# A change to a kernel

A Trainium2 kernel in raw Bass. Each change is traced through the code before it is run; then its result is given, and at the end why.

## The inputs

The reference program's inputs, by name, type and shape:

~~~text
x: float32 [3125, 128]
src: int32 [100000]
dst: int32 [100000]
edge_type_4: int32 [100000]
edge_weight: float32 [100000]
L0_gnn_W1w: float32 [128, 128]
L0_gnn_W1b: float32 [128]
L0_gnn_U1w: float32 [128, 128]
L0_gnn_U1b: float32 [128]
L0_gnn_W2w: float32 [128, 128]
L0_gnn_W2b: float32 [128]
L0_gnn_U2w: float32 [128, 128]
L0_gnn_U2b: float32 [128]
L0_gnn_W3w: float32 [128, 128]
L0_gnn_W3b: float32 [128]
L0_gnn_U3w: float32 [128, 128]
L0_gnn_U3b: float32 [128]
L0_gnn_bn_g: float32 [128]
L0_gnn_bn_b: float32 [128]
L0_gnn_m_w0: float32 [128, 128]
L0_gnn_m_b0: float32 [128]
L0_gnn_m_bng: float32 [128]
L0_gnn_m_bnb: float32 [128]
L0_gnn_m_w1: float32 [128, 128]
L0_gnn_m_b1: float32 [128]
L1_gnn_W: float32 [4, 128, 128]
L1_gnn_attn_src: float32 [4, 4, 32]
L1_gnn_attn_dst: float32 [4, 4, 32]
L1_gnn_bias: float32 [128]
L1_gnn_ln_gamma: float32 [128]
L1_gnn_ln_beta: float32 [128]
L2_gnn_q_w: float32 [128, 128]
L2_gnn_q_b: float32 [128]
L2_gnn_k_w: float32 [128, 128]
L2_gnn_v_w: float32 [128, 128]
L2_gnn_out_w: float32 [128, 128]
L2_gnn_out_b: float32 [128]
L2_gnn_g1: float32 [128]
L2_gnn_b1: float32 [128]
L2_gnn_lin1_w: float32 [512, 128]
L2_gnn_lin1_b: float32 [512]
L2_gnn_lin2_w: float32 [128, 512]
L2_gnn_lin2_b: float32 [128]
L2_gnn_g2: float32 [128]
L2_gnn_b2: float32 [128]
L3_gnn_Wm: float32 [257, 128]
L3_gnn_bm: float32 [128]
L3_gnn_W1: float32 [256, 128]
L3_gnn_b1: float32 [128]
L3_gnn_W2: float32 [128, 128]
L3_gnn_b2: float32 [128]
~~~

## The kernel

This version passes the check below. Parts that the changes do not touch are left out, as marked.

~~~python
from contextlib import ExitStack, contextmanager
import concourse.bass as bass
from concourse import mybir
F32 = mybir.dt.float32
F16 = mybir.dt.float16
BF16 = mybir.dt.bfloat16
I32 = mybir.dt.int32
ALU = mybir.AluOpType
ACT = mybir.ActivationFunctionType
AX = mybir.AxisListType
P = 128
N, D, E = 3125, 128, 100000
# ... lines 13 to 15 left out
HALF = 14
BODY = 2 * HALF
# ... lines 18 to 40 left out
FOUND = 4
BATCH = FOUND * P
# ... lines 43 to 51 left out
HS = D + H1
ARENA = 35040
BIG = 1e30
# ... lines 55 to 73 left out
    eng.nop(nofuse=True)
# ... lines 75 to 85 left out
def allocate(nc, ctx):
# ... lines 87 to 118 left out
    m.edge_w = sb("edge_w", [P, D])
# ... lines 120 to 123 left out
    m.psum = ctx.enter_context(nc.psum_tensor("psum", [P, 8, 512], F32))
# ... lines 125 to 156 left out
def setup_phase(nc, m, I):
    with phase(nc, "setup_phase") as sem:
        A = Arena(m)
# ... lines 160 to 204 left out
        ps = m.psum
        WGROUPS = SLOTS // 4
        (S_DSTF, S_LOI, S_HII, S_LO, S_HI, S_PREV) = range(1, 7)
        with nc.Block() as block:
            @block.gpsimd
            def _(eng):
# ... lines 211 to 236 left out
                eng.memset(neutral[:, R1 - RH:R1 + D], -BIG).then_inc(const, 1)
# ... lines 238 to 269 left out
            def _(eng):
# ... lines 271 to 286 left out
                eng.dma_start(m.edge_w[:, :], I["L3_gnn_Wm"][2 * D, :].partition_broadcast(P)).then_inc(l_small, 16)
# ... lines 288 to 345 left out
            def _(eng):
# ... lines 347 to 399 left out
                step(eng.tensor_scalar(m.reset[:, :], m.keep[:, :], -1.0, BIG, ALU.add, ALU.mult))
# ... lines 401 to 413 left out
                for r in range(REL):
                    step(eng.tensor_scalar(m.other_rel[:, :, r], typf, float(r), -BIG, ALU.not_equal, ALU.mult))
# ... lines 416 to 418 left out
                step(eng.tensor_scalar(m.whole_neg[:, :], ps[:, 5, 0:P], -1.0, BIG, ALU.add, ALU.mult))
# ... lines 420 to 432 left out
def layer0_edges(nc, m, I):
    with phase(nc, "layer0_edges") as sem:
        A = Arena(m)
# ... lines 436 to 452 left out
        ps = m.psum
# ... lines 454 to 457 left out
        carried = sem("x_carried")
# ... lines 459 to 467 left out
        summed = sem("rows_summed")
# ... lines 469 to 476 left out
        with nc.Block() as block:
            @block.sync
            def _(eng):
# ... lines 480 to 486 left out
                with eng.Fori(0, TURNS - 1) as i:
                    hold(eng, carried, i * BODY + 2)
# ... lines 489 to 492 left out
                    hold(eng, carried, i * BODY + HALF + 2)
# ... lines 494 to 497 left out
                hold(eng, carried, (TURNS - 1) * BODY + 2)
# ... lines 499 to 526 left out
            def _(eng):
# ... lines 528 to 533 left out
                eng.engine_nop().then_inc(carried, 1)
# ... lines 535 to 559 left out
                def group(i, g, started):
# ... lines 561 to 563 left out
                    for s in grouped(g) + [placed(g)]:
                        j = s % HALF
                        prev = xr[h][:, j - 1, :] if j else xr[1 - h][:, HALF - 1, :]
                        eng.wait_ge(carried, i * BODY + s + 1)
                        eng.scalar_tensor_tensor(out=xr[h][:, j, :], in0=prev, scalar=keeps[:, s:s + 1], in1=xr[h][:, j, :],
                                                 op0=ALU.mult, op1=ALU.add).then_inc(carried, 1)
                    eng.wait_ge(keys_in[h], 16 * i + 16)
                    eng.wait_ge(summed, i * GROUPS + g + 1)
# ... lines 572 to 584 left out
                def turn(i, started):
                    eng.wait_ge(carried, i * BODY + 1)
# ... lines 587 to 612 left out
            def _(eng):
# ... lines 614 to 616 left out
                eng.nop().then_inc(summed, DEEP)
# ... lines 618 to 627 left out
                def turn(i, started):
                    for g in range(GROUPS):
# ... lines 630 to 634 left out
                        t.then_inc(summed, 1)
# ... lines 636 to 643 left out
            def _(eng):
# ... lines 645 to 647 left out
                def keep_rows(i, v):
                    i, v = (i - 1, v + GROUPS) if v < 0 else (i, v)
                    k = len(grouped(v))
                    eng.wait_ge(summed, i * GROUPS + v + 1 + DEEP)
# ... lines 652 to 656 left out
                def turn(i, started):
# ... lines 658 to 660 left out
                    for g in range(GROUPS):
                        h, q = g // PER_HALF, g // 2
                        eng.wait_ge(summed, i * GROUPS + g + 1)
                        for k, s in enumerate(grouped(g)):
                            eng.wait_ge(carried, i * BODY + s + 2)
                            eng.activation(xv[g % DEEP][:, k, 0:D], xr[h][:, s % HALF, :], ACT.Copy, scale=vals[:, s:s + 1]).then_inc(weighed, 1)
                        s = placed(g)
                        eng.wait_ge(carried, i * BODY + s + 2)
                        if g % 2 == 0:
                            eng.wait_ge(put, i * PLACED + g + 2)
                        eng.activation(xp[q][:, g % 2, :], xr[h][:, s % HALF, :], ACT.Copy, scale=vals[:, s:s + 1]).then_inc(weighed, 1)
# ... lines 672 to 685 left out
    def __init__(self, eng, sem, start=0):
        self.eng, self.sem, self.n = eng, sem, start
# ... lines 688 to 702 left out
def layer0_nodes(nc, m, I):
    with phase(nc, "layer0_nodes") as sem:
        A = Arena(m)
# ... lines 706 to 713 left out
        sd_b, scale, shift = A(1), A(1), A(1)
# ... lines 715 to 722 left out
        ps = m.psum
# ... lines 724 to 755 left out
        with nc.Block() as block:
# ... lines 757 to 845 left out
            def _(eng):
# ... lines 847 to 864 left out
                for k, (at, n) in enumerate(CHUNKS):
                    eng.activation(hT[:, at:at + n], oT[:, at:at + n], ACT.Relu, bias=shift, scale=scale).then_inc(h_made, 1)
# ... lines 867 to 872 left out
                for k, (at, n) in enumerate(CHUNKS):
                    eng.activation(h2T[:, at:at + n], gT[:, at:at + n], ACT.Relu, bias=shift, scale=scale).then_inc(h2_made, 1)
# ... lines 875 to 890 left out
            def _(eng):
# ... lines 892 to 913 left out
                def norm(var, root, scaled, g, b):
# ... lines 915 to 918 left out
                    v.then(eng.tensor_tensor(scale, sd_b, c(g), ALU.mult))
                    v.then(eng.tensor_tensor(sd_b, mv_b[:, 0:1], scale, ALU.mult))
# ... lines 921 to 965 left out
        self.before = before
# ... lines 967 to 970 left out
def maxima_step(eng, step, resets, e, fwd, top, gap):
# ... lines 972 to 976 left out
    if step == 1:
        return eng.tensor_tensor_scan(flat(fwd), resets[:, 0:n], flat(e), -BIG, ALU.add, ALU.max)
    if step == 2:
        return eng.tensor_tensor_scan(flat(top)[:, ::-1], resets[:, 1:n + 1][:, ::-1], flat(fwd)[:, ::-1], -BIG, ALU.add, ALU.max)
    return eng.scalar_tensor_tensor(out=gap, in0=top, scalar=FLOOR, in1=e, op0=ALU.max, op1=ALU.subtract)
# ... lines 982 to 987 left out
def layer1_edges(nc, m, I):
    with phase(nc, "layer1_edges") as sem:
        A = Arena(m)
# ... lines 991 to 995 left out
        feat = [A(HALF, HS) for _ in range(RING - 1)]
        W = HALF * HS
        feat.append(m.xT[:, 0:W].rearrange("p (t f) -> p t f", f=HS))
# ... lines 999 to 1015 left out
        scored, weighed, summed = sem("score_steps"), sem("weight_steps"), sem("sum_steps")
# ... lines 1017 to 1035 left out
        with nc.Block() as block:
            @block.sync
            def _(eng):
                for c in range(2):
                    eng.dma_start(ed_all[:, c * T // 2:(c + 1) * T // 2, :], lanes(m.seg_dst)[:, c * T // 2:(c + 1) * T // 2, :]).then_inc(ed_in[c], 16)
                with eng.Fori(0, LOOPS) as i:
                    for k in range(RING):
                        hold(eng, summed, sums_before(i, k) + SUMS1)
# ... lines 1044 to 1048 left out
            def _(eng):
                eng.indirect_dma_start(out=ed_first, out_offset=None, in_=m.dst1,
                                       in_offset=bass.IndirectOffsetOnAxis(ap=m.lane_first[:, 0:1], axis=0)).then_inc(ed_first_in, 16)
                with eng.Fori(0, LOOPS) as i:
                    for k in range(RING):
# ... lines 1054 to 1056 left out
                        for j in range(HALF):
                            eng.indirect_dma_start(out=feat[k][:, j, :], out_offset=None, in_=m.table1,
                                                   in_offset=bass.IndirectOffsetOnAxis(ap=idx[k][:, j:j + 1], axis=0)).then_inc(landed[k], 16)
            @block.scalar
            def _(eng):
# ... lines 1062 to 1078 left out
                def exponentials(i, k):
# ... lines 1080 to 1084 left out
                    eng.activation(ex[k % 2], gap[k % 2], ACT.Exp, scale=-1.0).then_inc(exped, 1)
                    stage_resets(*half(i, k + 2))
                def set_apart(i, k, ts):
                    for t in ts:
                        eng.wait_ge(summed, sums_before(i, k) - SUMS1 + OLD1 + t + 1)
                        for r in range(REL - (t < BY_DVE)):
                            eng.activation(apart[:, t, r * D:(r + 1) * D], feat[k][:, t, 0:D], ACT.Copy, scale=hot[k % 2][:, t, r:r + 1]).then_inc(masked, 1)
                def turn(i, last):
                    for k in range(RING):
# ... lines 1094 to 1099 left out
                        hold(eng, summed, sums_before(i, k))
# ... lines 1101 to 1107 left out
                eng.wait_ge(summed, sums_before(LOOPS, 0))
                fill(RING - 1)
            @block.vector
            def _(eng):
                f = Steps(eng, begun)
                for h in range(2):
                    f.put(eng.memset(resets[h], -BIG))
                    f.put(eng.memset(all_keeps[h], 0.0))
                    f.put(eng.memset(sums[h], 0.0))
                f.put(eng.memset(fwd, -BIG))
                f.put(eng.memset(top[RING - 1], -BIG))
# ... lines 1119 to 1121 left out
                eng.engine_nop().then_inc(summed, SUMS1)
# ... lines 1123 to 1137 left out
                def score(i, k, step):
                    now = e[:, :, 1:COLS]
                    eng.wait_ge(scored, SCORES1 * nth(i, k) + step + 1)
                    if step == 0:
                        eng.wait_ge(landed[k], 16 * HALF * (i + 1))
                        eng.wait_ge(marks, nth(i, k) + 1)
                        ins = eng.tensor_tensor(score4, feat[k][:, :, D:HS], ed[:, edges(i, k), :], ALU.add)
# ... lines 1145 to 1152 left out
                def weigh(i, k, step):
# ... lines 1154 to 1156 left out
                    elif step > 1:
                        eng.wait_ge(weighed, weighed_before(i, k) + step)
                        eng.wait_ge(hot_made, nth(i, k) + 1)
                        eng.tensor_tensor(apart[:, 0:BY_DVE, (REL - 1) * D:], feat[k][:, 0:BY_DVE, 0:D],
                                          hot[k % 2][:, 0:BY_DVE, REL - 1:REL].broadcast_to([P, BY_DVE, D]), ALU.mult).then_inc(weighed, 1)
                    else:
                        eng.wait_ge(weighed, weighed_before(i, k) + 1)
                        by_head = feat[k][:, :, 0:D].rearrange("p t (a d) -> p t a d", d=D1)
                        eng.tensor_tensor(by_head, by_head, spread(weight, 3, [P, HALF, H1, D1]), ALU.mult).then_inc(weighed, 1)
                def add_up(i, k, weighs=True, scores=True):
                    v = LoopSteps(eng, summed, sums_before(i, k))
# ... lines 1168 to 1205 left out
def carry_sums(nc, m, states, chunks, heads):
    with phase(nc, f"carry_sums_{heads}") as sem:
        A = Arena(m)
# ... lines 1209 to 1213 left out
        add = [A(2, P) for _ in range(C)]
# ... lines 1215 to 1218 left out
        ps = m.psum
# ... lines 1220 to 1228 left out
        with nc.Block() as block:
# ... lines 1230 to 1257 left out
            def _(eng):
                v = Steps(eng, vec)
                end = m.lane_end
                for c in range(C):
# ... lines 1262 to 1266 left out
                    v.put(eng.memset(run[c][:, 2, 0:1], -BIG))
                    v.wait()
                    eng.engine_nop().then_inc(wide_made, 1)
                for c in range(C):
                    eng.wait_ge(turned, c + 1)
                    v.then(eng.tensor_tensor_scan(run[c][:, 2, 1:P + 1], m.whole_neg[:, :], ps[:, c, 2 * P:3 * P], -BIG, ALU.add, ALU.max))
# ... lines 1273 to 1310 left out
def layer1_nodes(nc, m, I):
    with phase(nc, "layer1_nodes") as sem:
        A = Arena(m)
# ... lines 1314 to 1323 left out
        ps = m.psum
# ... lines 1325 to 1341 left out
        with nc.Block() as block:
# ... lines 1343 to 1413 left out
            def _(eng):
                v = Steps(eng, vec)
                scale = float(D2) ** -0.5
                v.put(eng.tensor_tensor(kept_in, m.xN[:, :, :], spread(r("L1_gnn_bias"), 1, [P, NB, D]), ALU.add))
                v.put(eng.tensor_tensor(shifted, m.xN[:, :, :], spread(r("L1_gnn_ln_beta"), 1, [P, NB, D]), ALU.add))
                v.put(eng.tensor_scalar(q_bias, r("L2_gnn_q_b"), scale, None, ALU.mult))
# ... lines 1420 to 1465 left out
                def queries(k):
                    b0, b1 = blocks(k)
                    eng.wait_ge(qkv_sum, k + 1)
                    eng.scalar_tensor_tensor(out=q2[:, b0:b1, :], in0=ps[:, 2 + k % 2, 0:CHUNKS[k][1]].rearrange("p (b f) -> p b f", f=D), scalar=scale,
# ... lines 1470 to 1474 left out
def layer2_edges(nc, m, I):
    with phase(nc, "layer2_edges") as sem:
        A = Arena(m)
# ... lines 1478 to 1493 left out
        carried = sem("queries_carried")
        scored, summed = sem("score_steps"), sem("sum_steps")
# ... lines 1496 to 1509 left out
        with nc.Block() as block:
            @block.sync
            def _(eng):
                def load(i, k):
                    eng.dma_start(q[k % RING], lanes(m.seg_rows)[:, edges(i, k), :]).then_inc(q_in[k % RING], 16)
                def turn(i, last):
                    for k in range(RING):
                        hold(eng, carried, carried_before(i, k) + 1)
                        if k == 0 or not last:
                            load(i, k + RING - 1)
                        hold(eng, summed, sums_before(i, k) + SUMS2)
# ... lines 1521 to 1540 left out
            def _(eng):
# ... lines 1542 to 1550 left out
                with eng.Fori(0, LOOPS) as i:
                    for k in range(RING):
# ... lines 1553 to 1556 left out
                        eng.activation(ex[h], gap[h], ACT.Exp, scale=-1.0).then_inc(exped, 1)
                        stage_marks(k, edges(i, k + 2))
                        hold(eng, summed, sums_before(i, k) - SUMS2 + OLD2)
# ... lines 1560 to 1565 left out
            def _(eng):
                f = Steps(eng, begun)
                for h in range(2):
                    f.put(eng.memset(resets[h], -BIG))
                f.put(eng.memset(fwd, -BIG))
                f.put(eng.memset(rows[1][:, HALF - 1, 0:MAX], 0.0))
                f.put(eng.memset(rows[1][:, HALF - 1, MAX:R2], -BIG))
# ... lines 1573 to 1576 left out
                eng.engine_nop().then_inc(carried, 1)
                eng.engine_nop().then_inc(scored, 1)
                eng.engine_nop().then_inc(summed, SUMS2)
# ... lines 1580 to 1582 left out
                def carry(i, k, j):
# ... lines 1584 to 1586 left out
                    eng.wait_ge(carried, carried_before(i, k) + j)
                    eng.scalar_tensor_tensor(out=q[k][:, j, :], in0=q[k][:, j - 1, :] if j else q[k - 1][:, HALF - 1, :],
                                             scalar=carry_keeps[k % 2][:, j:j + 1], in1=q[k][:, j, :], op0=ALU.mult, op1=ALU.add).then_inc(carried, 1)
                def score(i, k, step):
                    eng.wait_ge(scored, scores_before(i, k) + step)
                    if step == 0:
                        eng.wait_ge(landed[k], 16 * HALF * (i + 1))
                        eng.wait_ge(carried, carried_before(i, k) + HALF)
# ... lines 1595 to 1600 left out
                def add_up(i, k, scores=True, carries=True):
                    v = LoopSteps(eng, summed, sums_before(i, k))
# ... lines 1603 to 1636 left out
def layer2_nodes(nc, m, I):
    with phase(nc, "layer2_nodes") as sem:
        A = Arena(m)
# ... lines 1640 to 1652 left out
        sd_b, scale, shift = A(1), A(1), A(1)
# ... lines 1654 to 1656 left out
        ps = m.psum
# ... lines 1658 to 1678 left out
        with nc.Block() as block:
# ... lines 1680 to 1756 left out
            def _(eng):
# ... lines 1758 to 1769 left out
                for k, (at, n) in enumerate(CHUNKS):
                    eng.activation(bT[:, at:at + n], sT[:, at:at + n], ACT.Identity, bias=shift, scale=scale).then_inc(b_made, 1)
# ... lines 1772 to 1780 left out
                for k, (at, n) in enumerate(CHUNKS):
                    eng.activation(sT[:, at:at + n], sT[:, at:at + n], ACT.Identity, bias=shift, scale=scale).then_inc(b2_made, 1)
# ... lines 1783 to 1798 left out
            def _(eng):
# ... lines 1800 to 1809 left out
                    eng.wait_ge(state_in[k], 16 * (b1 - b0))
                    t = top[:, b0:b1, :]
                    v.then(eng.tensor_tensor(t, own[:, b0:b1, :], st[:, b0:b1, MAX:R2], ALU.max))
                    v.put(eng.tensor_tensor(ex4[:, 0, b0:b1, :], st[:, b0:b1, MAX:R2], t, ALU.subtract))
                    v.then(eng.tensor_tensor(ex4[:, 1, b0:b1, :], own[:, b0:b1, :], t, ALU.subtract))
                    eng.engine_nop().then_inc(expo, 1)
                def values(k):
                    b0, b1 = blocks(k)
                    d, a, own_values = den[:, b0:b1, :], aN[:, b0:b1, :], kvn[:, b0:b1, D:2 * D]
                    eng.wait_ge(exped, k + 1)
                    v.then(eng.tensor_tensor(d, st[:, b0:b1, SUM:MAX], ex4[:, 0, b0:b1, :], ALU.mult))
                    v.then(eng.tensor_tensor(d, d, ex4[:, 1, b0:b1, :], ALU.add))
                    v.then(eng.tensor_scalar(d, d, 1e-16, None, ALU.add))
                    v.then(eng.reciprocal(d, d))
                    for j in range(2):
                        v.put(eng.tensor_tensor(ex4[:, j, b0:b1, :], ex4[:, j, b0:b1, :], d, ALU.mult))
                    v.wait()
                    for j, x in ((0, a), (1, own_values)):
                        x4 = x.rearrange("p b (a d) -> p b a d", d=D2)
                        v.put(eng.tensor_tensor(x4, x4, spread(ex4[:, j, b0:b1, :], 3, [P, b1 - b0, H2, D2]), ALU.mult))
                    v.wait()
                    eng.tensor_tensor(a, a, own_values, ALU.add).then_inc(a_made, 1)
                def sums(k):
                    at, n = CHUNKS[k]
                    eng.wait_ge(o_sum, k + 1)
                    eng.scalar_tensor_tensor(out=sT[:, at:at + n], in0=ps[:, 2 + k % 2, 0:n], scalar=c("L2_gnn_out_b"), in1=m.xT[:, at:at + n],
                                             op0=ALU.add, op1=ALU.add).then_inc(s_made, 1)
                    moments(s_made, k)
                def moments(made, k):
                    at, n = REALCH[k]
                    eng.wait_ge(made, k + 1)
                    v.put(eng.bn_stats(st_b[:, k, :], sT[:, at:at + n]))
                in_turns((own_scores, exponents, values, None, sums))
                def norm(var, root, scaled, gamma, beta):
                    v.wait()
                    eng.bn_aggr(mv_b, st_b).then_inc(var, 1)
                    eng.wait_ge(root, 1)
                    v.then(eng.reciprocal(sd_b, sd_b))
                    v.then(eng.tensor_tensor(scale, sd_b, c(gamma), ALU.mult))
                    v.then(eng.tensor_tensor(sd_b, mv_b[:, 0:1], scale, ALU.mult))
                    eng.tensor_tensor(shift, c(beta), sd_b, ALU.subtract).then_inc(scaled, 1)
                    eng.wait_ge(scaled, 1)
                norm(var1, root1, scale1, "L2_gnn_g1", "L2_gnn_b1")
                for k in range(NCH + 1):
                    if k < NCH:
                        hk = hid[k % 2][:, :, 0:CHUNKS[k][1]]
                        eng.wait_ge(hid_made, FF * (k + 1))
                        eng.scalar_tensor_tensor(out=hk, in0=hk, scalar=0.01, in1=hk, op0=ALU.mult, op1=ALU.max).then_inc(leaky, 1)
                    if k == 0:
                        continue
                    at, n = CHUNKS[k - 1]
                    eng.wait_ge(l2_sum, k)
                    eng.scalar_tensor_tensor(out=sT[:, at:at + n], in0=ps[:, 4 + (k - 1) % 2, 0:n], scalar=c("L2_gnn_lin2_b"), in1=bT[:, at:at + n],
                                             op0=ALU.add, op1=ALU.add).then_inc(s2_made, 1)
                    moments(s2_made, k - 1)
                norm(var2, root2, scale2, "L2_gnn_g2", "L2_gnn_b2")
                def outputs(k):
                    b0, b1 = blocks(k)
                    eng.wait_ge(n_t, k + 1)
                    eng.tensor_tensor(y[:, b0:b1, :], ps[:, 6 + k % 2, 0:CHUNKS[k][1]].rearrange("p (b f) -> p b f", f=D), m.xN[:, b0:b1, :], ALU.add).then_inc(y_made, 1)
                    eng.wait_ge(y_made, k + 1)
                    for b in range(b0, b1):
                        v.put(eng.bn_stats(st_n[:, b, :], y[:, b, :]))
                    v.wait()
                    for b in range(b0, b1):
                        v.put(eng.bn_aggr(mv_n[:, b, :], st_n[:, b, :]))
                    v.wait()
                    eng.engine_nop().then_inc(varn, 1)
                def norm_behind(k):
                    b0, b1 = blocks(k)
                    eng.wait_ge(rootn, k + 1)
                    v.then(eng.reciprocal(sd_n[:, b0:b1], sd_n[:, b0:b1]))
                    for b in range(b0, b1):
                        v.put(eng.tensor_scalar(m.xN[:, b, :], y[:, b, :], mv_n[:, b, 0:1], sd_n[:, b:b + 1], ALU.subtract, ALU.mult))
                    v.wait()
                    eng.engine_nop().then_inc(x_made, 1)
                in_turns((outputs, None, norm_behind))
def out2(out, k, n):
    return out[:, k % 2, 0:n // P, :]
def layer3_edges(nc, m, I):
# ... lines 1890 to 1896 stand in the diff
        parts = [A(NB, D, dt=BF16) for _ in range(3)]
        keys = A(BATCH, dt=F16)
        hot = [A(BATCH, dt=BF16) for _ in range(NB)]
        turned_rows = A(BATCH)
        resets = [A(D, HALF + 1) for _ in range(2)]
        act_vals = A(BODY)
        idx = [A(HALF, dt=I32) for _ in range(2)]
        block_ids = A(NB)
# ... lines 1905 to 1911 stand in the diff
        high_made, rest_made, mid_made, low_made = sem("high_parts"), sem("rests"), sem("middle_parts"), sem("low_parts")
        keys_in, hot_made, hot_used = sem("keys_landed"), sem("one_hots_made"), sem("one_hots_used")
        evicted, turned = sem("rows_evicted"), sem("rows_turned")
        vals_staged, scaled = sem("weights_staged"), sem("weights_scaled")
        spread_out = [sem(f"resets_spread{h}") for h in range(2)]
        summed, found_summed, carried, scanned = sem("messages_summed"), sem("found_messages_summed"), sem("maxima_carried"), sem("halves_scanned")
        turned_back = [sem(f"states_made{h}") for h in range(2)]
        staged = [sem(f"indices_staged{h}") for h in range(2)]
        landed = [sem(f"rows_landed{h}") for h in range(2)]
        stored = [sem(f"states_stored{h}") for h in range(2)]
        TAB_HALF = [(0, NB // 2), (NB // 2, NB)]
        with nc.Block() as block:
            @block.sync
            def _(eng):
                for k, (a, b) in enumerate(TAB_HALF):
                    eng.dma_start(tab[:, a:b, :], m.table3.rearrange("(b p) f -> p b f", p=P)[:, a:b, :]).then_inc(tab_in[k], 16)
                def load_keys(t):
                    eng.dma_start(keys, m.src_lanes[t, :].rearrange("t l -> (t l)").partition_broadcast(P)).then_inc(keys_in, 16)
                def store(i, h):
                    hold(eng, turned_back[h], i + 1)
                    eng.dma_start(lanes(m.rows3)[:, bass.ds(i * BODY + h * HALF, HALF), :], rows[h]).then_inc(stored[h], 16)
                for h in range(2):
                    eng.nop().then_inc(stored[h], 16)
                load_keys(bass.ds(BODY + BODY - FOUND, FOUND))
                store(0, 0)
                with eng.Fori(1, TURNS - 1) as i:
                    hold(eng, hot_made, i * NB)
                    load_keys(bass.ds(i * BODY + 2 * BODY - FOUND, FOUND))
                    store(i - 1, 1)
                    store(i, 0)
                store(TURNS - 2, 1)
                store(TURNS - 1, 0)
                store(TURNS - 1, 1)
                for h in range(2):
                    eng.wait_ge(stored[h], 16 * TURNS + 16)
            @block.gpsimd
            def _(eng):
                eng.iota(block_ids, [[P, NB]], base=-HALF_N, channel_multiplier=1,
                         allow_small_or_imprecise_dtypes=True).then_inc(ids_made, 1)
                def gather(i, h, n):
                    hold(eng, staged[h], i + 1)
                    for j in range(n):
                        eng.indirect_dma_start(out=feat[h][:, j, :], out_offset=None, in_=m.table3,
                                               in_offset=bass.IndirectOffsetOnAxis(ap=idx[h][:, j:j + 1], axis=0)).then_inc(landed[h], 16)
                for h in range(2):
                    gather(0, h, HALF)
                with eng.Fori(1, TURNS) as i:
                    hold(eng, summed, 2 * i)
                    gather(i, 0, HALF)
                    hold(eng, summed, 2 * i + 1)
                    gather(i, 1, HALF - FOUND)
            @block.scalar
            def _(eng):
                for h in range(2):
                    eng.activation(idx[h], m.src[:, h * HALF:(h + 1) * HALF], ACT.Copy).then_inc(staged[h], 1)
                def split():
                    for k, (a, b) in enumerate(TAB_HALF):
                        eng.wait_ge(tab_in[k], 16)
                        eng.activation(parts[0][:, a:b, :], tab[:, a:b, :], ACT.Copy).then_inc(high_made, 1)
                    for k, (a, b) in enumerate(TAB_HALF):
                        eng.wait_ge(rest_made, k + 1)
                        eng.activation(parts[1][:, a:b, :], tab[:, a:b, :], ACT.Copy).then_inc(mid_made, 1)
                def next_indices(i, h, before):
# ... lines 1975 to 1989 stand in the diff
                    eng.activation(resets[h][:, :, 1:HALF + 1],
                                   spread(m.reset[:, bass.ds(i * BODY + h * HALF, HALF)], 1, [P, D, HALF]), ACT.Copy).then_inc(spread_out[h], 1)
                def turn_back(i, h):
                    eng.wait_ge(scanned, 2 * i + h + 2)
                    eng.wait_ge(stored[h], 16 * i + 16)
                    eng.activation(rows[h], maxima[h][:, :, 1:HALF + 1].rearrange("p f t -> p t f"), ACT.Copy).then_inc(turned_back[h], 1)
                eng.wait_ge(begun, 2)
                spread_resets(0, 0)
                spread_resets(0, 1)
                scale(0, 0, HALF)
                split()
                next_indices(0, 0, HALF)
                scale(0, 1, HALF)
                turn_back(0, 0)
                spread_resets(1, 0)
                next_indices(0, 1, HALF)
                with eng.Fori(1, TURNS) as i:
                    scale(i, 0, HALF)
                    turn_back(i - 1, 1)
                    spread_resets(i, 1)
                    eng.wait_ge(hot_used, i * NB + NB)
                    eng.wait_ge(turned, i)
                    eng.activation(turned_rows, found, ACT.Copy).then_inc(evicted, 1)
                    next_indices(i, 0, i * HALF + HALF)
                    scale(i, 1, HALF - FOUND)
                    turn_back(i, 0)
                    spread_resets(i + 1, 0)
                    next_indices(i, 1, i * (HALF - FOUND) + HALF)
                turn_back(TURNS - 1, 1)
            @block.tensor
            def _(eng):
                eng.nop().then_inc(turned, 1)
                eng.nop().then_inc(hot_used, NB)
                eng.wait_ge(low_made, 2)
                with eng.Fori(1, TURNS) as i:
                    for b in range(NB):
                        eng.wait_ge(hot_made, i * NB - NB + min(b + LEAD, NB))
                        for p, part in enumerate(parts):
                            t = eng.matmul(found, part[:, b, :], hot[b], start=(b == 0 and p == 0), stop=(b == NB - 1 and p == 2))
                        t.then_inc(hot_used, 1)
                    eng.wait_ge(evicted, i)
                    eng.wait_ge(found_summed, i * FOUND - FOUND + 1)
                    for k in range(FOUND):
                        t = eng.transpose(rows_found[:, k, :], turned_rows[:, k * P:(k + 1) * P], m.ident[:, :])
                    t.then_inc(turned, 1)
            @block.vector
            def _(eng):
                f = Steps(eng, begun)
                for h in range(2):
                    f.put(eng.memset(resets[h], -BIG))
                f.then(eng.memset(maxima[1], -BIG))
                eng.engine_nop().then_inc(found_summed, 1)
                eng.engine_nop().then_inc(scanned, 1)
                eng.engine_nop().then_inc(summed, 1)
                eng.wait_ge(scanned, 1)
                def split():
                    for k, (a, b) in enumerate(TAB_HALF):
                        eng.wait_ge(high_made, k + 1)
                        eng.tensor_tensor(tab[:, a:b, :], tab[:, a:b, :], parts[0][:, a:b, :], ALU.subtract).then_inc(rest_made, 1)
                    for k, (a, b) in enumerate(TAB_HALF):
                        eng.wait_ge(mid_made, k + 1)
                        eng.tensor_tensor(parts[2][:, a:b, :], tab[:, a:b, :], parts[1][:, a:b, :], ALU.subtract).then_inc(low_made, 1)
                def one_hot(k, b):
                    eng.wait_ge(keys_in, 16 * k)
                    eng.wait_ge(hot_used, k * NB - NB + b + 1)
# ... lines 2055 to 2065 stand in the diff
                        for j in range(n, HALF):
                            s = h * HALF + j
                            eng.scalar_tensor_tensor(out=by_edge[:, j + 1, :], in0=m.edge_w[:, :], scalar=act_vals[:, s:s + 1],
                                                     in1=rows_found[:, j - n, :], op0=ALU.mult, op1=ALU.add).then_inc(found_summed, 1)
                    for hot_of in hots[:1]:
                        one_hot(*hot_of)
                    eng.wait_ge(spread_out[h], i + 1)
                    eng.wait_ge(carried, 2 * i + h + 1)
                    eng.wait_ge(summed, 2 * i + h + 2)
                    if n < HALF:
# ... lines 2076 to 2082 stand in the diff
                eng.wait_ge(ids_made, 1)
                half(0, 0, HALF, HALF, [(1, b) for b in range(EARLY)])
                split()
                half(0, 1, HALF, HALF, [(1, b) for b in range(EARLY, NB)])
                with eng.Fori(1, TURNS - 1) as i:
                    half(i, 0, HALF, i * HALF + HALF, [(i + 1, b) for b in range(EARLY)])
                    half(i, 1, HALF - FOUND, i * (HALF - FOUND) + HALF, [(i + 1, b) for b in range(EARLY, NB)])
                last = TURNS - 1
                half(last, 0, HALF, last * HALF + HALF, [])
                half(last, 1, HALF - FOUND, last * (HALF - FOUND) + HALF, [])
                eng.wait_ge(scanned, 2 * TURNS + 1)
                f.then(eng.tensor_copy(m.lane_end[:, 0:D], maxima[1][:, :, HALF]))
def layer3_nodes(nc, m, I, result):
    with phase(nc, "layer3_nodes") as sem:
        A = Arena(m)
        lane_max = A(P + 1)
        row = A(D)
        own = A(NB, D)
        agg = A(NB, D)
        aT, hT = A(NP), A(NP)
        y = A(NB, D)
        st_n = A(NB, 6)
        mv_n = A(NB, 2)
        sd_n = A(NB)
        ps = m.psum
        def r(name):
            return m.rows[:, ROWS.index(name), :]
        NCH = len(CHUNKS)
        row_in, fixed = sem("first_rows_landed"), sem("first_rows_fixed")
        agg_in = [sem(f"maxima_landed{k}") for k in range(NCH)]
        vec = sem("vector_steps")
        l_t, l_made, l_back, merged = sem("lanes_turned"), sem("lane_maxima"), sem("lane_maxima_turned"), sem("rows_merged")
        d_sum, d_made, a_made, a_t, a_k = sem("target_part_summed"), sem("target_part_made"), sem("agg_made"), sem("agg_turned"), sem("agg_kept")
        h_sum, h_made, y_sum, y_made = sem("hidden_summed"), sem("hidden_made"), sem("y_summed"), sem("y_made")
        varn, rootn, x_made, out_done = sem("node_variance"), sem("node_root"), sem("x_made"), sem("result_stored")
        with nc.Block() as block:
            @block.gpsimd
            def _(eng):
                eng.indirect_dma_start(out=row, out_offset=None, in_=m.rows3,
                                       in_offset=bass.IndirectOffsetOnAxis(ap=m.first_end[:, 0:1], axis=0)).then_inc(row_in, 16)
                eng.wait_ge(merged, 1)
                eng.indirect_dma_start(out=m.rows3, out_offset=bass.IndirectOffsetOnAxis(ap=m.first_fix[:, 0:1], axis=0),
                                       in_=row, in_offset=None).then_inc(fixed, 16)
                eng.wait_ge(fixed, 16)
                for k in range(NCH):
                    for b in range(*blocks(k)):
                        eng.indirect_dma_start(out=agg[:, b, :], out_offset=None, in_=m.rows3,
                                               in_offset=bass.IndirectOffsetOnAxis(ap=m.end[:, b:b + 1], axis=0)).then_inc(agg_in[k], 16)
            @block.sync
            def _(eng):
                for k in range(NCH):
                    b0, b1 = blocks(k)
                    eng.wait_ge(x_made, k + 1)
                    if b1 < NB:
                        eng.dma_start(result[b0 * P:b1 * P, :].rearrange("(b p) f -> p b f", p=P), m.xN[:, b0:b1, :]).then_inc(out_done, 16)
                    else:
                        eng.dma_start(result[b0 * P:N, :], m.xN[0:TAIL, b0, :]).then_inc(out_done, 16)
                eng.wait_ge(out_done, 16 * NCH)
            @block.tensor
            def _(eng):
                def turn(k):
                    eng.wait_ge(a_made, k + 1)
                    if k >= 2:
                        eng.wait_ge(a_k, k - 1)
                    for n, b in enumerate(range(*blocks(k))):
                        t = eng.transpose(ps[:, k % 2, n * P:(n + 1) * P], agg[:, b, :], m.ident[:, :])
                    t.then_inc(a_t, 1)
                def hidden(k):
                    at, n = CHUNKS[k]
                    if k >= 2:
                        eng.wait_ge(h_made, k - 1)
                    eng.matmul(ps[:, 4 + k % 2, 0:n], m.w3[:, 2, :], m.xT[:, at:at + n], start=True, stop=False)
                    eng.wait_ge(a_k, k + 1)
                    eng.matmul(ps[:, 4 + k % 2, 0:n], m.w3[:, 3, :], aT[:, at:at + n], start=False, stop=True).then_inc(h_sum, 1)
                def outputs(k):
                    eng.wait_ge(h_made, k + 1)
                    if k >= 2:
                        eng.wait_ge(y_made, k - 1)
                    for n, b in enumerate(range(*blocks(k))):
                        t = eng.matmul(ps[:, 6 + k % 2, n * P:(n + 1) * P], hT[:, b * P:(b + 1) * P], m.w3[:, 4, :], start=True, stop=True)
# ... lines 2163 to 2190 left out
            def _(eng):
                v = Steps(eng, vec)
                v.put(eng.memset(lane_max[:, 0:1], -BIG))
                eng.wait_ge(l_t, 1)
                v.then(eng.tensor_tensor_scan(lane_max[:, 1:P + 1], m.whole_neg[:, :], ps[:, 6, 0:P], -BIG, ALU.add, ALU.max))
# ... lines 2196 to 2261 left out
    arrays, I, outs = {}, {}, []
# ... lines 2263 to 2265 left out
        I[name] = nc.dram_tensor(f"in_{name}_dram", a.shape, _mybir.dt.from_np(a.dtype), kind="ExternalInput").ap()
# ... lines 2267 to 2273 left out
~~~

## The check

Each version is built for the chip and then run in the instruction-level simulator with its race detector on. The run must end, and the outputs must be finite and agree with the reference within bounds. A version can fail by a data race, a semaphore race, a deadlock, NaN or inf, wrong values, a read of memory that it has not written, or a refusal by the build. The simulator fills memory that was never written with NaN and refuses most reads of bytes that still belong to an earlier tile. The race detector takes semaphore waits and drains, with what follows from them, as order. Queue order serves between TensorE's matmuls and transposes, except in the row-tile case below; on another engine it does not order a compute instruction's write after an earlier compute instruction's read, whatever the distance. It also counts as data races, when nothing orders them, two engines on one PSUM bank and 32-partition quadrant, reads included; two matmuls from different row tiles of one tiling mode into one bank and quadrant; and two Pool instructions in which different Q7 cores both read or both write the same 16 partitions, the cores being counted from each operand's start partition. A wait on an engine's compute instruction covers its earlier compute instructions. Most reads of SBUF or PSUM bytes last written under another tensor's name are refused, padding included.

## Change 1, to the kernel above

~~~diff
--- before.py
+++ after.py
@@ -1890,7 +1890,6 @@
     with phase(nc, "layer3_edges") as sem:
         A = Arena(m)
         feat = [A(HALF, D) for _ in range(2)]
-        msg = A(D, HALF + 1)
         maxima = [A(D, HALF + 1) for _ in range(2)]
         rows = [A(HALF, D) for _ in range(2)]
         tab = A(NB, D)
@@ -1905,7 +1904,8 @@
         ps = m.psum
         found = ps[:, 0, :]
         rows_found = ps[:, 2, :].rearrange("p (k f) -> p k f", f=D)
-        scaled_w = ps[:, 4:8, :].rearrange("p a (k f) -> p (a k) f", f=D)[:, 0:HALF, :]
+        msg = ps[:, 4:8, :].rearrange("p a c -> p (a c)")[:, 0:D * (HALF + 1)]
+        by_edge = msg.rearrange("p (f t) -> p t f", t=HALF + 1)
         begun = sem("states_begun")
         ids_made = sem("block_ids_made")
         tab_in = [sem(f"table_landed{k}") for k in range(2)]
@@ -1975,15 +1975,13 @@
                     hold(eng, landed[h], 16 * before)
                     eng.activation(idx[h], m.src[:, bass.ds(i * BODY + BODY + h * HALF, HALF)], ACT.Copy).then_inc(staged[h], 1)
                 def scale(i, h, n):
-                    eng.wait_ge(summed, 2 * i + h + 1)
+                    eng.wait_ge(scanned, 2 * i + h + 1)
                     if h == 0:
-                        if not isinstance(i, int):
-                            eng.wait_ge(found_summed, i * FOUND - FOUND + 1)
                         eng.activation(act_vals, m.val[:, bass.ds(i * BODY, BODY)], ACT.Copy).then_inc(vals_staged, 1)
                         eng.wait_ge(vals_staged, i + 1)
                     for j in range(n):
                         s = h * HALF + j
-                        t = eng.activation(scaled_w[:, j, :], m.edge_w[:, :], ACT.Copy, scale=act_vals[:, s:s + 1])
+                        t = eng.activation(by_edge[:, j + 1, :], m.edge_w[:, :], ACT.Copy, scale=act_vals[:, s:s + 1])
                     t.then_inc(scaled, 1)
                 def spread_resets(i, h):
                     hold(eng, scanned, 2 * i + h)
@@ -2055,11 +2053,10 @@
                     eng.tensor_scalar(hot[b], keys, block_ids[:, b:b + 1], None, ALU.is_equal).then_inc(hot_made, 1)
                 def half(i, h, n, before, hots):
                     eng.wait_ge(scanned, 2 * i + h + 1)
-                    eng.tensor_copy(msg[:, :, 0], maxima[1 - h][:, :, HALF]).then_inc(carried, 1)
+                    eng.tensor_copy(by_edge[:, 0, :], maxima[1 - h][:, :, HALF]).then_inc(carried, 1)
                     eng.wait_ge(landed[h], 16 * before)
                     eng.wait_ge(scaled, 2 * i + h + 1)
-                    by_edge = msg.rearrange("p f t -> p t f")
-                    eng.tensor_tensor(by_edge[:, 1:n + 1, :], feat[h][:, 0:n, :], scaled_w[:, 0:n, :], ALU.add).then_inc(summed, 1)
+                    eng.tensor_tensor(by_edge[:, 1:n + 1, :], feat[h][:, 0:n, :], by_edge[:, 1:n + 1, :], ALU.add).then_inc(summed, 1)
                     if n < HALF:
                         eng.wait_ge(turned, i + 1)
                         eng.wait_ge(vals_staged, i + 1)
@@ -2076,7 +2073,7 @@
                         eng.wait_ge(found_summed, i * FOUND + 1)
                     eng.wait_ge(turned_back[h], i)
                     eng.tensor_tensor_scan(maxima[h].rearrange("p f t -> p (f t)"), resets[h].rearrange("p f t -> p (f t)"),
-                                           msg.rearrange("p f t -> p (f t)"), -BIG, ALU.add, ALU.max).then_inc(scanned, 1)
+                                           msg, -BIG, ALU.add, ALU.max).then_inc(scanned, 1)
                     for hot_of in hots[1:]:
                         one_hot(*hot_of)
                 EARLY = HALF - 1
~~~

### Trace

**1. The hunks in order.**
- 1890: the SBUF tile `msg = A(D, HALF + 1)` goes. This frees 128·15·4 = 7680 bytes per partition.
- 1905: `scaled_w` (banks 4 to 7) goes. `msg` becomes the first 1920 fp32 words of banks 4 to 7, and `by_edge` is a [P, 15, 128] view of it.
- 1975: `scale` waits on `scanned` instead of `summed`. A wait on `found_summed` goes. ACT now writes `by_edge[:, j + 1, :]`.
- 2055: the carry writes `by_edge[:, 0, :]`. The add reads and writes `by_edge[:, 1:n + 1, :]`, and the local view goes.
- 2076: the scan reads the flat `msg`.

**2. Shape and banks.** The slice `ps[:, 4:8, :]` gives 4·512 = 2048 words, and 15·128 = 1920 fit. Word `f*15 + t` holds edge slot t of feature f. Slot t for f = 0 to 127 therefore runs from word t to word 1905 + t. Bank limits lie at words 512, 1024 and 1536, so every slot, slot 0 included, touches all four banks 4, 5, 6 and 7, on all four quadrants. `found` is bank 0 and `rows_found` is bank 2, so neither overlaps.

**3. Are the new operands legal?**
- The add takes `feat` from SBUF and one input from PSUM.
- The scan takes `resets` from SBUF and `msg` from PSUM.
- The found step takes `m.edge_w` from SBUF and `rows_found` from PSUM, and writes PSUM.

No instruction has two PSUM tensor inputs, which the Trainium skill's PSUM page forbids on VectorE. All PSUM writes are fp32. ScalarE and VectorE may both write PSUM, and the skill allows one instruction to read several banks. Nothing in these operands is a ground for refusal.

**4. Is every word of `msg` written before the scan?** In `half(0, 0, HALF, ...)` the carry writes slot 0, and ACT writes slots 1 to 14 in `scale(0, 0, HALF)`. The add rewrites those slots after `eng.wait_ge(scaled, 1)`. For i ≥ 1, h = 1, n = 10: ACT writes slots 1 to 10, and the found steps write `by_edge[:, j + 1, :]` for j = 10 to 13, which are slots 11 to 14. The scan then waits with `found_summed, i * FOUND + 1`. All 1920 words are fresh under the tensor `ps`, and words 1920 to 2047 are never read.

**5. Does dropping the `found_summed` wait expose `act_vals`?** `scale(i, 0)` overwrites `act_vals`, which the found steps of `half(i - 1, 1)` read. Its new wait is `scanned` ≥ 2i + 1. The initial `engine_nop` gives 1 and each scan adds 1, so 2i + 1 means that the scan of (i - 1, 1) is done. Before that scan VectorE waited for `found_summed` ≥ (i - 1)·4 + 1. At i = 2 that is 5, which is the initial 1 plus the four steps of trip 1. The reads are therefore complete, and the stronger wait replaces the removed one.

**6. Can ACT overwrite slots that a scan still reads?** `scale(0, 1)` waits for `scanned` ≥ 2, which is the initial 1 plus scan (0, 0). `scale(1, 0)` waits for 3, and the last, `scale(TURNS - 1, 1)`, waits for 2·TURNS, the scan just before its own half. Reuse of slots 1 to 14 is ordered against the previous scan, and also against the previous add.

**7. Does the later wait on ACT make a cycle?** Take `scale(i, 1)`, which needs scan (i, 0).
- That scan needs `spread_out[0]` ≥ i + 1. `spread_resets(i, 0)` gives it at the end of the preceding ACT trip.
- It needs `turned_back[0]` ≥ i, which comes from `turn_back(i - 1, 0)`, earlier on ACT.
- It needs `scaled` ≥ 2i + 1, from `scale(i, 0)`, also earlier.
- One one-hot stands before it: `one_hot(i + 1, 0)` needs `hot_used` ≥ i·NB + 1. TensorE posts that from the one-hots of the preceding trip.

`scale(i, 0)` needs scan (i - 1, 1), whose `turned` ≥ i comes from the eviction of the preceding ACT trip. No cycle appears on the printed lines.

**8. What orders the carry against ACT's writes?** VectorE runs:

`eng.wait_ge(scanned, 2 * i + h + 1)`
`eng.tensor_copy(by_edge[:, 0, :], maxima[1 - h][:, :, HALF]).then_inc(carried, 1)`

Only after this come the waits on `landed[h]` and `scaled`. ACT runs:

`eng.wait_ge(scanned, 2 * i + h + 1)`
`t = eng.activation(by_edge[:, j + 1, :], m.edge_w[:, :], ACT.Copy, scale=act_vals[:, s:s + 1])`

Both sides are released by the same value of `scanned`. Previously the carry wrote SBUF while ACT wrote PSUM. Now both write banks 4 to 7, though different words.

Does an indirect edge exist? `carried` is waited on only by VectorE in the printed lines: `eng.wait_ge(carried, 2 * i + h + 1)`. Between its `scanned` wait and its writes, ACT adds at most `vals_staged`, which it increments itself. In the other direction the copy stands ahead of the `scaled` wait.

First trip: `scale(0, 0)` follows `begun` ≥ 2 and `scanned` ≥ 1, both posted before the carry. VectorE goes from `ids_made` straight to the copy. No edge lies between the copy and the fourteen activations.

Middle trip, i = 2, h = 1: both wait for `scanned` ≥ 6. `scale(2, 1)` also follows `evicted` and `next_indices`, but these depend on PE and the gathers, not on carry (2, 1). Last trip: both wait for 2·TURNS, with the same gap.

**9. Does the disjointness of words help?** The skill's PSUM page says that two different engines in one bank and 32-partition quadrant at once raise `PSUM_COLLISION`, whether the bytes overlap or not, and that colliding writes are mostly dropped. Slot 0 lies in all four banks, as step 2 counts, and all 128 partitions are used on both sides. The check counts such an unordered pair as a data race, so the suspicion holds.

**10. Remaining VectorE accesses against ACT.** The add waits for `scaled` ≥ 2i + h + 1, which covers all of that half's activations, although only the last one increments. The found steps and the scan come later on VectorE, and ACT's next `scale` waits for the scan. The carry is the one unordered pair. TensorE writes banks 0 and 2 only.

**11. Weighing.** Shapes, space, initialisation, `act_vals` and progress close on printed lines. The carry copy on VectorE and the `scale` activations on ScalarE both enter banks 4 to 7 after the same `scanned` count, with no wait between them. The gap exists on every schedule, from half (0, 0) on. The forecast is a data race in the form of a PSUM bank conflict, met before any wrong value could be compared.

Verdict before the run: it fails with a data race (chance of passing: 4 in 100).

### Result

The version failed with a data race.

~~~text
PsumBankConflict: PSUM bank conflict (core 0): Activation WRITE(psum) and the earlier DVE WRITE(psum) both use PSUM bank 4, partitions 0-31, and nothing orders them: the earlier instruction is DVE instruction #6760 and engine Activation is only synchronized with DVE instructions through #6758.
Prior Instruction I-10274 : DVE TensorCopy wait:S[layer3_edges_halves_scanned]>=1 out=[dt.float32@psum_set+2048:[[4096, 128], [15, 128]]] in=[dt.float32@arena_set+5518:[[35040, 128], [15, 128]]]  update:S[layer3_edges_maxima_carried]++1
Current Instruction I-9924 : ACT Activation wait:S[layer3_edges_weights_staged]>=1 out=[dt.float32@psum_set+2049:[[4096, 128], [15, 128]]] in=[dt.float32@edge_w_set:[[128, 128], [1, 128]], 0, dt.float32@arena_set+30016:[[35040, 128], [1, 1]], 0] func=ActivationFunctionType.Copy 
~~~

## Trying a fix

Step 8 found it: #6760 is the carry copy (I-10274, `psum_set+2048`), and I-9924 is the Activation of `scale` on slot 1 (`+2049`), synchronized with DVE only through #6758. `scale` must wait for that half's carry, whose count is `carried` ≥ 2i + h + 1.

~~~diff
--- before.py
+++ after.py
@@ -1976,5 +1976,5 @@
                     eng.activation(idx[h], m.src[:, bass.ds(i * BODY + BODY + h * HALF, HALF)], ACT.Copy).then_inc(staged[h], 1)
                 def scale(i, h, n):
-                    eng.wait_ge(scanned, 2 * i + h + 1)
+                    eng.wait_ge(carried, 2 * i + h + 1)
                     if h == 0:
                         eng.activation(act_vals, m.val[:, bass.ds(i * BODY, BODY)], ACT.Copy).then_inc(vals_staged, 1)
~~~

Carry (i, h) brings `carried` to 2i + h + 1 and follows the previous scan, so the order for `act_vals` and old slots remains. The next carry follows `scaled`, so no increment races the wait. The new risk is a cycle: carries follow trailing one-hots and, at (0, 1), `split`. What `split` waits for comes from ACT work before the waiting `scale`, and TensorE's matmuls, which post the one-hots' `hot_used`, precede its `evicted` wait. `msg` and its shape stay in PSUM. A pass is likely. Chance of passing: 90 in 100.

The patched version passed the check.

The pass bears out that the missing order between carry and `scale` was the fault, and that no cycle or second fault lay behind it in the simulator; the patched version was not run on a chip. The patch cures the fault. It gives up the overlap of `scale` with the carry and with the preceding half's trailing one-hots, and at (0, 1) with VectorE's `split`. `msg` stays in PSUM.

## Why change 1 failed

The rule comes from the check and from the Trainium skill's PSUM page: two engines must not use one bank and 32-partition quadrant unordered, even at different words. Before the change the carry wrote `msg` in SBUF while ACT wrote `scaled_w` in PSUM, so no bank was shared and the two needed no order between them; `scale` then waited for `summed`, and the carry for `scanned`. Where the accesses overlap on a chip, the skill gives `PSUM_COLLISION`, status 1004 and mostly dropped writes.

The trace in hindsight. Step 8 decided it, with the bank overlap supplied by steps 2 and 9. All three hold.

Recounted and holding: words 1905 + t, slots 11 to 14, `found_summed` 5 at i = 2, `scanned` 6 for i = 2, h = 1, and 2·TURNS on the last half.

The `begun` count in step 8 leans on the partly left-out `Steps` class, but the race does not depend on it. Step 7's progress and step 3's operand legality were not tested to the end by the failing run. The patched version's pass settles operand legality for the simulator, and progress too, there with the later release of `scale` by `carried`.

To carry over. When a buffer moves from SBUF into PSUM banks that another engine also writes, list the accesses to those banks by both engines and look for an order, by a wait or by what follows from other waits, between each pair on different engines that shares a bank and a 32-partition quadrant, even at disjoint words. A strided view can put every slot in every bank.
